# Filler matmuls in the attention loop to keep the tensor engine clocked up, with a new zero weight tile and updated constant-setup counts

A Trainium2 kernel in raw Bass, reviewed for correctness before it was run.

## The reference

~~~python
import numpy as np
import jax
import jax.numpy as jnp
def _softmax(x, axis=-1):
    return jax.nn.softmax(x, axis=axis)
def _gelu(x):
    return jax.nn.gelu(x, approximate=True)
def _silu(x):
    return jax.nn.silu(x)
def _sigmoid(x):
    return jax.nn.sigmoid(x)
def _layernorm(x, axis=-1, eps=1e-05):
    m = jnp.mean(x, axis=axis, keepdims=True)
    v = jnp.var(x, axis=axis, keepdims=True)
    return (x - m) / jnp.sqrt(v + eps)
def _scatter_add(tgt, idx, src, axis=0):
    return tgt.at[idx].add(src)
def _segment_sum(src, seg, n):
    return jax.ops.segment_sum(src, seg, n)
kernel_name = 'mk_flamingo_gated_d2_seqx_r8_328ff1'
def setup_inputs(seed: int=0):
    np.random.seed(seed)
    _w = jnp.asarray
    def _rec_inputs():
        import jax
        import jax.numpy as jnp
        _rk = jax.random.key(seed)
        x = -0.0002928 + 1 * jax.random.normal(jax.random.fold_in(_rk, 1), (1, 1024, 128), jnp.float32)
        _lenS = 1024 - jax.random.randint(jax.random.fold_in(_rk, 7), (1,), 0, max(1, 1024 // 4) + 1, jnp.int32)
        _lenS2 = 6404 - jax.random.randint(jax.random.fold_in(_rk, 8), (1,), 0, max(1, 6404 // 4) + 1, jnp.int32)
        _ctx_1024P = jax.random.normal(jax.random.fold_in(_rk, 11), (1, 16, 128), jnp.float32)
        _ctx_1024c = jax.random.dirichlet(jax.random.fold_in(_rk, 511), 0.3 * jnp.ones((16,), jnp.float32), (1, 6404))
        _ctx_1024t = jnp.einsum('bsk,bkd->bsd', _ctx_1024c, _ctx_1024P)
        _ctx_1024t = _ctx_1024t * jax.lax.rsqrt(jnp.mean(jnp.square(_ctx_1024t)) + 1e-12) * 0.953939
        ctx_1024 = -1.39393e-06 + 0.999914 * (_ctx_1024t + 0.3 * jax.random.normal(jax.random.fold_in(_rk, 611), (1, 6404, 128), jnp.float32))
        _validS = jnp.arange(1024)[None, :] < _lenS[:, None]
        _validS2 = jnp.arange(6404)[None, :] < _lenS2[:, None]
        _causal = jnp.tril(jnp.ones((1024, 1024), dtype=bool))
        mask_Bx1xSxS2_bf1 = jnp.ones((1, 1, 1024, 6404), dtype=bool)
        _g = jax.random.normal(jax.random.fold_in(_rk, 9001), (2, 2), jnp.float32)
        _g = jnp.sign(_g) * jnp.maximum(jnp.abs(_g), 1.0) + (_g == 0) * 1.0
        g_xattn = _g[0]
        g_ffn = _g[1]
        return (x, ctx_1024, mask_Bx1xSxS2_bf1, g_xattn, g_ffn)
    x, ctx_1024, mask_Bx1xSxS2_bf1, g_xattn, g_ffn = _rec_inputs()
    def _L0_xattn_setup():
        import jax, jax.numpy as jnp
        import numpy as np
        N_HEADS = 16
        key = jax.random.key(seed)
        ks = jax.random.split(key, 8)
        B, Tq, Tkv, C = (2, 256, 256, 128)
        std = 0.02
        return {'q': jax.random.normal(ks[0], (B, Tq, C), jnp.float32), 'k': jax.random.normal(ks[1], (B, Tkv, C), jnp.float32), 'v': jax.random.normal(ks[2], (B, Tkv, C), jnp.float32), 'Wq': jax.random.normal(ks[3], (C, C), jnp.float32) * std, 'bq': jnp.zeros((C,), jnp.float32), 'Wk': jax.random.normal(ks[4], (C, C), jnp.float32) * std, 'bk': jnp.zeros((C,), jnp.float32), 'Wv': jax.random.normal(ks[5], (C, C), jnp.float32) * std, 'bv': jnp.zeros((C,), jnp.float32), 'Wo': jax.random.normal(ks[6], (C, C), jnp.float32) * std, 'bo': jnp.zeros((C,), jnp.float32)}
    _L0_xattn_all = _L0_xattn_setup()
    _L0_xattn_in = {k: v for k, v in _L0_xattn_all.items() if k in ('Wq', 'bq', 'Wk', 'bk', 'Wv', 'bv', 'Wo', 'bo')}
    del _L0_xattn_all
    def _L0_ffn_setup():
        import jax, jax.numpy as jnp
        import numpy as np
        B, N, D, E, MULT = (4, 256, 128, 8, 4)
        F = D * MULT
        def _top2_gate(xn, Wg):
            logits = jnp.einsum('bnd,ed->bne', xn, Wg)
            probs = jax.nn.softmax(logits, axis=-1)
            top1 = jnp.argmax(probs, axis=-1)
            t1v = jnp.take_along_axis(probs, top1[..., None], axis=-1)[..., 0]
            masked = jnp.where(jax.nn.one_hot(top1, probs.shape[-1], dtype=bool), -jnp.inf, probs)
            top2 = jnp.argmax(masked, axis=-1)
            t2v = jnp.take_along_axis(masked, top2[..., None], axis=-1)[..., 0]
            denom = t1v + t2v + 1e-09
            combine = jnp.stack([t1v / denom, t2v / denom], axis=-1)
            idx = jnp.stack([top1, top2], axis=-1)
            return (combine, idx)
        key = jax.random.key(seed)
        ks = jax.random.split(key, 8)
        s_in = 1.0 / np.sqrt(D)
        s_hid = 1.0 / np.sqrt(F)
        return {'x': jax.random.normal(ks[0], (B, N, D), dtype=jnp.float32), 'gamma': jnp.ones((D,), dtype=jnp.float32), 'beta': jnp.zeros((D,), dtype=jnp.float32), 'Wg': jax.random.normal(ks[1], (E, D), dtype=jnp.float32) * s_in, 'W1': jax.random.normal(ks[2], (E, D, F), dtype=jnp.float32) * s_in, 'b1': jax.random.normal(ks[3], (E, F), dtype=jnp.float32) * 0.01, 'W2': jax.random.normal(ks[4], (E, F, D), dtype=jnp.float32) * s_hid, 'b2': jax.random.normal(ks[5], (E, D), dtype=jnp.float32) * 0.01}
    _L0_ffn_all = _L0_ffn_setup()
    _L0_ffn_in = {k: v for k, v in _L0_ffn_all.items() if k in ('gamma', 'beta', 'Wg', 'W1', 'b1', 'W2', 'b2')}
    del _L0_ffn_all
    def _L1_xattn_setup():
        import jax, jax.numpy as jnp
        import numpy as np
        EMBED = 128
        HEADS = 16
        HEAD_DIM = EMBED // HEADS
        N, S = (4, 256)
        key = jax.random.key(seed)
        ks = jax.random.split(key, 12)
        scale = 1.0 / np.sqrt(EMBED)
        inp = {'values': jax.random.normal(ks[0], (N, S, EMBED), jnp.float32), 'keys': jax.random.normal(ks[1], (N, S, EMBED), jnp.float32), 'queries': jax.random.normal(ks[2], (N, S, EMBED), jnp.float32), 'mask': jnp.ones((N, 1, S, S), dtype=bool), 'Wv': jax.random.normal(ks[3], (EMBED, EMBED), jnp.float32) * scale, 'bv': jnp.zeros((EMBED,), jnp.float32), 'Wk': jax.random.normal(ks[4], (EMBED, EMBED), jnp.float32) * scale, 'bk': jnp.zeros((EMBED,), jnp.float32), 'Wq': jax.random.normal(ks[5], (EMBED, EMBED), jnp.float32) * scale, 'bq': jnp.zeros((EMBED,), jnp.float32), 'Wo': jax.random.normal(ks[6], (EMBED, EMBED), jnp.float32) * scale, 'bo': jnp.zeros((EMBED,), jnp.float32)}
        return inp
    _L1_xattn_all = _L1_xattn_setup()
    _L1_xattn_in = {k: v for k, v in _L1_xattn_all.items() if k in ('Wv', 'bv', 'Wk', 'bk', 'Wq', 'bq', 'Wo', 'bo')}
    del _L1_xattn_all
    def _L1_ffn_setup():
        import jax, jax.numpy as jnp
        import numpy as np
        D = 128
        H = 256
        E = 8
        K = 2
        B, T = (4, 256)
        key = jax.random.key(seed)
        ks = jax.random.split(key, 7)
        s = 0.02
        return {'x': jax.random.normal(ks[0], (B, T, D), dtype=jnp.float32), 'W1': jax.random.normal(ks[1], (E, D, 2 * H), dtype=jnp.float32) * s, 'b1': jnp.zeros((E, 2 * H), dtype=jnp.float32), 'W2': jax.random.normal(ks[2], (E, H, D), dtype=jnp.float32) * s, 'b2': jnp.zeros((E, D), dtype=jnp.float32), 'Wr': jax.random.normal(ks[3], (D, E), dtype=jnp.float32) * s, 'br': jnp.zeros((E,), dtype=jnp.float32)}
    _L1_ffn_all = _L1_ffn_setup()
    _L1_ffn_in = {k: v for k, v in _L1_ffn_all.items() if k in ('W1', 'b1', 'W2', 'b2', 'Wr', 'br')}
    del _L1_ffn_all
    return {'x': x, 'ctx_1024': ctx_1024, 'mask_Bx1xSxS2_bf1': mask_Bx1xSxS2_bf1, 'g_xattn': g_xattn, 'g_ffn': g_ffn, 'L0_xattn_Wq': _L0_xattn_in['Wq'], 'L0_xattn_bq': _L0_xattn_in['bq'], 'L0_xattn_Wk': _L0_xattn_in['Wk'], 'L0_xattn_bk': _L0_xattn_in['bk'], 'L0_xattn_Wv': _L0_xattn_in['Wv'], 'L0_xattn_bv': _L0_xattn_in['bv'], 'L0_xattn_Wo': _L0_xattn_in['Wo'], 'L0_xattn_bo': _L0_xattn_in['bo'], 'L0_ffn_gamma': _L0_ffn_in['gamma'], 'L0_ffn_beta': _L0_ffn_in['beta'], 'L0_ffn_Wg': _L0_ffn_in['Wg'], 'L0_ffn_W1': _L0_ffn_in['W1'], 'L0_ffn_b1': _L0_ffn_in['b1'], 'L0_ffn_W2': _L0_ffn_in['W2'], 'L0_ffn_b2': _L0_ffn_in['b2'], 'L1_xattn_Wv': _L1_xattn_in['Wv'], 'L1_xattn_bv': _L1_xattn_in['bv'], 'L1_xattn_Wk': _L1_xattn_in['Wk'], 'L1_xattn_bk': _L1_xattn_in['bk'], 'L1_xattn_Wq': _L1_xattn_in['Wq'], 'L1_xattn_bq': _L1_xattn_in['bq'], 'L1_xattn_Wo': _L1_xattn_in['Wo'], 'L1_xattn_bo': _L1_xattn_in['bo'], 'L1_ffn_W1': _L1_ffn_in['W1'], 'L1_ffn_b1': _L1_ffn_in['b1'], 'L1_ffn_W2': _L1_ffn_in['W2'], 'L1_ffn_b2': _L1_ffn_in['b2'], 'L1_ffn_Wr': _L1_ffn_in['Wr'], 'L1_ffn_br': _L1_ffn_in['br']}
def reference(x, ctx_1024, mask_Bx1xSxS2_bf1, g_xattn, g_ffn, L0_xattn_Wq, L0_xattn_bq, L0_xattn_Wk, L0_xattn_bk, L0_xattn_Wv, L0_xattn_bv, L0_xattn_Wo, L0_xattn_bo, L0_ffn_gamma, L0_ffn_beta, L0_ffn_Wg, L0_ffn_W1, L0_ffn_b1, L0_ffn_W2, L0_ffn_b2, L1_xattn_Wv, L1_xattn_bv, L1_xattn_Wk, L1_xattn_bk, L1_xattn_Wq, L1_xattn_bq, L1_xattn_Wo, L1_xattn_bo, L1_ffn_W1, L1_ffn_b1, L1_ffn_W2, L1_ffn_b2, L1_ffn_Wr, L1_ffn_br):
    import jax
    import jax.numpy as jnp
    def _L0_xattn_ref(q, k, v, Wq, bq, Wk, bk, Wv, bv, Wo, bo):
        import jax, jax.numpy as jnp
        import numpy as np
        N_HEADS = 16
        b, t, c = q.shape
        h = N_HEADS
        d = c // h
        scale = d ** (-0.5)
        qh = (q @ Wq.T + bq).reshape(b, t, h, d).transpose(0, 2, 1, 3)
        kh = (k @ Wk.T + bk).reshape(b, -1, h, d).transpose(0, 2, 1, 3)
        vh = (v @ Wv.T + bv).reshape(b, -1, h, d).transpose(0, 2, 1, 3)
        attn = jnp.einsum('bhtd,bhsd->bhts', qh, kh) * scale
        attn = jax.nn.softmax(attn, axis=-1)
        out = jnp.einsum('bhts,bhsd->bhtd', attn, vh)
        out = out.transpose(0, 2, 1, 3).reshape(b, t, c)
        return out @ Wo.T + bo
    def _L0_ffn_ref(x, gamma, beta, Wg, W1, b1, W2, b2):
        import jax, jax.numpy as jnp
        import numpy as np
        B, N, D, E, MULT = (4, 256, 128, 8, 4)
        F = D * MULT
        def _top2_gate(xn, Wg):
            logits = jnp.einsum('bnd,ed->bne', xn, Wg)
            probs = jax.nn.softmax(logits, axis=-1)
            top1 = jnp.argmax(probs, axis=-1)
            t1v = jnp.take_along_axis(probs, top1[..., None], axis=-1)[..., 0]
            masked = jnp.where(jax.nn.one_hot(top1, probs.shape[-1], dtype=bool), -jnp.inf, probs)
            top2 = jnp.argmax(masked, axis=-1)
            t2v = jnp.take_along_axis(masked, top2[..., None], axis=-1)[..., 0]
            denom = t1v + t2v + 1e-09
            combine = jnp.stack([t1v / denom, t2v / denom], axis=-1)
            idx = jnp.stack([top1, top2], axis=-1)
            return (combine, idx)
        residual = x
        mu = jnp.mean(x, axis=-1, keepdims=True)
        var = jnp.mean(jnp.square(x - mu), axis=-1, keepdims=True)
        xn = (x - mu) / jnp.sqrt(var + 1e-05) * gamma + beta
        combine, idx = _top2_gate(xn, Wg)
        n_expert = Wg.shape[0]
        onehot = jax.nn.one_hot(idx, n_expert, dtype=x.dtype)
        gates = jnp.einsum('bns,bnse->ebn', combine, onehot)
        def body(acc, params):
            w1, b1e, w2, b2e, g = params
            h = jax.nn.gelu(jnp.einsum('bnd,df->bnf', xn, w1) + b1e, approximate=True)
            y = jnp.einsum('bnf,fd->bnd', h, w2) + b2e
            return (acc + g[..., None] * y, None)
        out, _ = jax.lax.scan(body, jnp.zeros_like(x), (W1, b1, W2, b2, gates))
        return residual + out
    def _L1_xattn_ref(values, keys, queries, mask, Wv, bv, Wk, bk, Wq, bq, Wo, bo):
        import jax, jax.numpy as jnp
        import numpy as np
        EMBED = 128
        HEADS = 16
        HEAD_DIM = EMBED // HEADS
        N, S = (4, 256)
        n, q_len = (queries.shape[0], queries.shape[1])
        v = (values @ Wv.T + bv).reshape(n, -1, HEADS, HEAD_DIM)
        k = (keys @ Wk.T + bk).reshape(n, -1, HEADS, HEAD_DIM)
        q = (queries @ Wq.T + bq).reshape(n, -1, HEADS, HEAD_DIM)
        energy = jnp.einsum('nqhd,nkhd->nhqk', q, k)
        energy = jnp.where(mask, energy, jnp.float32(-1e+20))
        attn = jax.nn.softmax(energy / np.sqrt(HEAD_DIM), axis=-1)
        out = jnp.einsum('nhqk,nkhd->nqhd', attn, v).reshape(n, q_len, EMBED)
        return out @ Wo.T + bo
    def _L1_ffn_ref(x, W1, b1, W2, b2, Wr, br):
        import jax, jax.numpy as jnp
        import numpy as np
        D = 128
        H = 256
        E = 8
        K = 2
        B, T = (4, 256)
        Bb, Tt, Dd = x.shape
        xf = x.reshape(-1, Dd)
        logits = xf @ Wr + br
        topk_val, topk_idx = jax.lax.top_k(logits, K)
        scores = jax.nn.softmax(topk_val, axis=-1)
        h = jnp.einsum('nd,edh->enh', xf, W1) + b1[:, None, :]
        a, g = jnp.split(h, 2, axis=-1)
        act = jax.nn.silu(a) * g
        out_e = jnp.einsum('enh,ehd->end', act, W2) + b2[:, None, :]
        out_ne = out_e.transpose(1, 0, 2)
        gathered = jnp.take_along_axis(out_ne, topk_idx[:, :, None], axis=1)
        out = jnp.sum(gathered * scores[:, :, None], axis=1)
        return out.reshape(Bb, Tt, Dd)
    x = x + jnp.tanh(g_xattn[0]) * _L0_xattn_ref(_layernorm(x, axis=-1), ctx_1024, ctx_1024, L0_xattn_Wq, L0_xattn_bq, L0_xattn_Wk, L0_xattn_bk, L0_xattn_Wv, L0_xattn_bv, L0_xattn_Wo, L0_xattn_bo)
    x = x + jnp.tanh(g_ffn[0]) * _L0_ffn_ref(_layernorm(x, axis=-1), L0_ffn_gamma, L0_ffn_beta, L0_ffn_Wg, L0_ffn_W1, L0_ffn_b1, L0_ffn_W2, L0_ffn_b2)
    x = x + jnp.tanh(g_xattn[1]) * _L1_xattn_ref(ctx_1024, ctx_1024, _layernorm(x, axis=-1), mask_Bx1xSxS2_bf1, L1_xattn_Wv, L1_xattn_bv, L1_xattn_Wk, L1_xattn_bk, L1_xattn_Wq, L1_xattn_bq, L1_xattn_Wo, L1_xattn_bo)
    x = x + jnp.tanh(g_ffn[1]) * _L1_ffn_ref(_layernorm(x, axis=-1), L1_ffn_W1, L1_ffn_b1, L1_ffn_W2, L1_ffn_b2, L1_ffn_Wr, L1_ffn_br)
    return x
_drawn_inputs = setup_inputs
def setup_inputs(seed=0):
    import zlib
    import numpy as np
    out = dict(_drawn_inputs(seed))
    spreads = {'g_ffn': (-1.0, 0.6),
     'L0_xattn_bq': (0.0, 0.8),
     'L0_xattn_bk': (0.0, 2.0),
     'L0_xattn_bv': (0.0, 0.1),
     'L0_xattn_bo': (0.0, 0.1),
     'L0_ffn_gamma': (1.0, 0.2),
     'L0_ffn_beta': (0.0, 0.1),
     'L1_xattn_bv': (0.0, 0.1),
     'L1_xattn_bk': (0.0, 2.0),
     'L1_xattn_bq': (0.0, 0.1),
     'L1_xattn_bo': (0.0, 0.1),
     'L1_ffn_b1': (0.0, 0.8),
     'L1_ffn_b2': (0.0, 0.331),
     'L1_ffn_br': (0.0, 0.1)}
    factors = {'L0_xattn_Wq': 8.0,
     'L0_xattn_Wk': 8.0,
     'L0_ffn_b1': 6.533,
     'L0_ffn_b2': 4.78,
     'L1_ffn_W1': 6.642,
     'L1_ffn_W2': 6.313}
    for name, (base, spread) in spreads.items():
        noise = np.random.default_rng([zlib.crc32(name.encode()), seed]).standard_normal(out[name].shape)
        drawn = base * np.exp(spread * noise) if base else spread * noise
        out[name] = jnp.asarray(drawn.astype(out[name].dtype))
    for name, factor in factors.items():
        out[name] = (out[name] * factor).astype(out[name].dtype)
    return out
~~~

## The kernel before

This version passed the check below.

Parts that the change does not touch are left out, as marked.

~~~python
from contextlib import ExitStack
import concourse.bass as bass
import numpy as np
from concourse import mybir
F32 = mybir.dt.float32
F32R = mybir.dt.float32r
BF16 = mybir.dt.bfloat16
F8 = mybir.dt.float8e5
U8 = mybir.dt.uint8
U16 = mybir.dt.uint16
I32 = mybir.dt.int32
ALU = mybir.AluOpType
ACT = mybir.ActivationFunctionType
AX = mybir.AxisListType
P = 128
C = 128
H = 16
HD = C // H
TQ = 1024
TK = 6404
QT = TQ // P
NFULL = TK // P
TAIL = TK - NFULL * P
NT = NFULL + 1
HALF = 512
E = 8
FF = 512
EPS = 1e-5
SCALE = float(HD) ** -0.5
MASKED = -1e20
PARTS = 2
KR = PARTS * PARTS * HD
ROWS_MAX = KR + 1
ROWS_EXP = KR + 3
HB = 64
KW = NT * P
KRING = 2
QRING = 3
VW = HD + 1
QG = 4
QGW = TQ // QG
KST = 3
PSLOTS = 6
EB = 3
LAG = 2
WARM = 5
KCH = -(-TK // HALF)
NPAIR = HALF // P
NU = KCH * NPAIR
AHEAD = 8
OUT_AT = 4
ROWS_AT = 47
K_GROUPS = [(0, 3), (3, 6), (6, 9), (9, KCH)]
def max_units(h):
    seq = [("max", h + 1, j) for j in range(AHEAD, NU)] if h + 1 < H else []
    seq += [("max", h + 2, j) for j in range(AHEAD)] if h + 2 < H else []
    if h:
        seq.insert(min(OUT_AT, len(seq)), ("out", h - 1, 0))
    steps = [[] for _ in range(NT)]
    for i, unit in enumerate(seq):
        steps[max(i * NT // max(len(seq), NT), OUT_AT if unit[0] == "out" else 0)].append(unit)
    return steps
FIRST_UNITS = [("max", 0, j) for j in range(NU)] + [("max", 1, j) for j in range(AHEAD)]
UNITS = FIRST_UNITS + [u for h in range(H) for step in max_units(h) for u in step] + [("out", H - 1, 0)]
UNIT_AT = {u: n for n, u in enumerate(UNITS)}
def score_units(h):
    steps = [[("score", h, 2 * t), ("score", h, 2 * t + 1)] for t in range(NT)]
    if h + 1 < H:
        steps[ROWS_AT].append(("rows", h + 1, 0))
    return steps
SCORES = [("rows", 0, 0)] + [u for h in range(H) for step in score_units(h) for u in step]
SCORE_AT = {u: n for n, u in enumerate(SCORES)}
MCH = 5
def width(t):
    return P if t < NFULL else TAIL
def block_kernel(nc, a, out):
    with ExitStack() as ctx:
        def sb(name, shape, dt=F32):
            return ctx.enter_context(nc.sbuf_tensor(name, shape, dt))
        sems = {}
        def sem(name):
            if name not in sems:
                sems[name] = ctx.enter_context(nc.semaphore(name))
            return sems[name]
        k_parts = [nc.dram_tensor(f"k_parts{l}", [C, PARTS, TK], F32, kind="Internal").ap() for l in range(2)]
        q_parts = [nc.dram_tensor(f"q_parts{l}", [C, PARTS, TQ], F32, kind="Internal").ap() for l in range(2)]
        gate_rows = [nc.dram_tensor(f"gate_rows{l}", [E, TQ], F32, kind="Internal").ap() for l in range(2)]
        ps = ctx.enter_context(nc.psum_tensor("ps", [P, 8, HALF], F32))
        def flat3(t):
            return t[:, :, :].rearrange("p a b -> p (a b)")
        ctx_t = sb("ctx_t", [P, TK])
# ... lines 92 to 95 left out
        gate_bc = k_ring[:, 0:E * TQ].bitcast(F32).rearrange("p (e q) -> p e q", e=E)
        v_all = sb("v_all", [P, NT, H, VW])
        probs = sb("probs", [P, PSLOTS, TQ])
        mask_stage = [flat3(probs)[:, n * MCH * TQ // 4:(n + 1) * MCH * TQ // 4].bitcast(U8) for n in range(2)]
        mask_junk = flat3(probs)[:, 3 * TQ:3 * TQ + MCH * TQ // 4].bitcast(BF16)
        h_ring = probs[:, 0:2, :].rearrange("p a (b c) -> p (a b) c", b=2)
        hg_ring = probs[:, 2:6, :].rearrange("p a (b c) -> p (a b) c", b=2)
        big = sb("big", [P, NT * TQ // 4])
        w1_0 = big[:, 0:E * FF].rearrange("p (e f) -> p e f", e=E)
        w2_0 = big[:, E * FF:2 * E * FF].rearrange("p (e t d) -> p e t d", e=E, t=4)
        mask_n = big[:, :].bitcast(F8).rearrange("p (t q) -> p t q", t=NT)
        spare = big[:, 2 * E * FF:]
        k_st = [of[:, 0:KST * PARTS * HALF].bitcast(F32R).rearrange("p (a b w) -> p a b w", a=KST, b=PARTS)
                for of in (flat3(probs)[:, 2 * TQ:], spare)]
        gate_t = spare[0:E, KST * PARTS * HALF:KST * PARTS * HALF + TQ]
        q_st = flat3(probs)[:, 0:2 * PARTS * HALF].bitcast(F32R).rearrange("p (a b w) -> p a b w", a=2, b=PARTS)
        x_t = spare[:, 0:TQ]
        y_t = probs[:, 1, :]
        x_n = y_t.rearrange("p (t c) -> p t c", c=C)
        x_sb = sb("x_sb", [P, QT, C])
        o_all = sb("o_all", [P, QT, C])
        x_ln = flat3(o_all).rearrange("p (t c) -> p t c", c=C)
        o_raw = sb("o_raw", [P, QGW])
        m_part = sb("m_part", [P, 2, 2, NPAIR, KCH])
        m_neg = sb("m_neg", [P, 2, NPAIR])
        m_pad = sb("m_pad", [P, NPAIR, P])
        r_den = sb("r_den", [P, QT])
        w_att = sb("w_att", [P, 2, 4, C])
        b_col = sb("b_col", [P, 2, 2])
        b_row = sb("b_row", [P, 2, 2, C])
        gb_row = sb("gb_row", [P, 2, C])
        w_gate = sb("w_gate", [P, 2, E])
        br_row = sb("br_row", [P, E])
        b1_col = sb("b1_col", [P, 2, E * 4])
        b2_sb = sb("b2_sb", [E, 2, C])
        g_raw = sb("g_raw", [P, 4])
        g_tanh = sb("g_tanh", [P, 4])
        ident_f = sb("ident_f", [P, P])
        neg_i = sb("neg_i", [P, P], BF16)
        ones_f = sb("ones_f", [P, 1])
        rank = sb("rank", [P, E])
        st = sb("st", [P, QT, 6])
        mv = sb("mv", [P, QT, 2])
        var_e = sb("var_e", [P, QT])
        std = sb("std", [P, QT])
        r_std = sb("r_std", [P, QT])
        ga_at = (KST * PARTS * HALF) + TQ
        ga = spare[:, ga_at:ga_at + 6 * QT * E].rearrange("p (n t e) -> p n t e", n=6, t=QT)
        gs = spare[:, ga_at + 6 * QT * E:ga_at + 6 * QT * E + 6 * QT].rearrange("p (n t) -> p n t", n=6)
        m_sum = sb("m_sum", [P, NFULL // MCH + 1])
        m_tot = sb("m_tot", [P, 1])
        flag_f = sb("flag_f", [1, 1])
        flag = sb("flag", [1, 1], I32)
        def mx(slot):
            return ps[:, 2 * slot:2 * slot + 2, :]
        def e_bank(unit):
            return 4 + SCORE_AT[unit] % EB
        def flat(ap):
            return ap.rearrange("p a b -> p (a b)")
        NCH = -(-TK // HALF)
        chunk_w = [min(HALF, TK - HALF * c) for c in range(NCH)]
        CTX_CHUNKS = [(0, 2 * HALF), (2 * HALF, 6 * HALF), (6 * HALF, TK)]
        ATT_IN, SMALL_IN = 8 * 16, 16 * 9
        K_IN, Q_IN = 4 * 16, 4 * 16
        RING_SET = 4 + 2 * KRING, 6 + 2 * KRING
        def attention_weights(eng, l):
            for w in "kqvo":
                eng.dma_start(w_att[:, l, "qkvo".index(w), :], a[f"w{w}{l}"]).then_inc(sem(f"att_w_in{l}"), 16)
# ... lines 164 to 173 left out
        def _(sp):
# ... lines 175 to 260 left out
            def load_heads(l):
                for h in range(KRING, H):
                    if h >= QRING:
                        sp.wait_ge(sem(f"scored{l}"), SCORE_AT["score", h - QRING, 2 * NT - 1] + 1)
                        load_queries(l, h)
                    for g, (_, c1) in enumerate(K_GROUPS):
                        tile = min(4 * c1, NT) - 1
                        sp.wait_ge(sem(f"scored{l}"), SCORE_AT["score", h - KRING, 2 * tile + 1] + 1)
                        load_keys(l, h, g)
# ... lines 270 to 296 left out
            sp.wait_ge(sem("out_stored"), 16)
        @block.gpsimd
        def _(pool):
            chain = [0]
            def link(ins):
                chain[0] += 1
                ins.then_inc(sem("pool_chain"), 1)
                pool.wait_ge(sem("pool_chain"), chain[0])
            def set_ring(l):
                wide = E * TQ if l else KRING * KW
                if l:
                    pool.wait_ge(sem("gated0"), 2 * E * 4)
                cleared = []
                if l == 0:
                    cleared += [k_ring[row:row + 32, off + TK:off + KW] for row in (0, HB) for off in range(0, KRING * KW, KW)]
                    cleared += [q_ring[row:row + 32, :] for row in (KR, HB + KR)]
                for n, part in enumerate(cleared):
                    nc.gpsimd.memset(part.bitcast(F32), 0.0).then_inc(sem("ring_set"), 1)
                    pool.wait_ge(sem("ring_set"), n + 1)
                for n, row in enumerate((KR, HB + KR)):
                    nc.gpsimd.memset(k_ring[row:row + 32, 0:wide].bitcast(F32), 1.0).then_inc(sem("ring_set"), 1)
                    pool.wait_ge(sem("ring_set"), RING_SET[l] - 1 + n)
            def constants():
                link(nc.gpsimd.memset(ident_f[:, :], 0.0))
                nc.gpsimd.affine_select(out=ident_f[:, :], in_=ident_f[:, :], compare_op=ALU.not_equal, fill=1.0,
                                        base=0, pattern=[[-1, P]], channel_multiplier=1).then_inc(sem("ident"), 1)
                pool.wait_ge(sem("ident"), 1)
                set_ring(0)
                for e in range(E):
                    nc.gpsimd.memset(rank[:, e:e + 1], float(E - e)).then_inc(sem("rank"), 1)
                nc.gpsimd.memset(ones_f[:, :], 1.0).then_inc(sem("rank"), 1)
                nc.gpsimd.memset(m_pad[:, :, :], 0.0).then_inc(sem("rank"), 1)
                nc.gpsimd.tensor_scalar(neg_i[:, :], ident_f[:, :], MASKED, 0.0, ALU.mult, ALU.add).then_inc(sem("rank"), 1)
                pool.wait_ge(sem("rank"), E + 3)
            constants()
            set_ring(1)
        @block.scalar
        def _(act):
            A = nc.scalar.activation
            def project_k():
                for c in range(NCH):
                    w = chunk_w[c]
                    act.wait_ge(sem("k_proj0"), c + 1)
                    if c >= KST:
                        act.wait_ge(sem(f"k_stored0_{c % KST}"), 16 * (c // KST))
                    A(k_st[0][:, c % KST, 0, 0:w], ps[:, c % 2, 0:w], ACT.Identity, bias=b_col[:, 0, 1:2]).then_inc(sem("k_evac0"), 1)
            def set_v(c):
                n = min(4, NFULL - 4 * c)
                act.wait_ge(sem("v_proj0"), c + 1)
                bank = ps[:, 4 + c % 4, :].rearrange("p (t h d) -> p t h d", t=4, h=H)
                A(v_all[:, 4 * c:4 * c + n, :, 0:HD], bank[:, 0:n], ACT.Identity).then_inc(sem("v_set0"), 1)
                if c == NCH - 1:
                    act.wait_ge(sem("v_init"), 2)
                    A(v_all[0:TAIL, NFULL:NT, :, 0:HD], bank[0:TAIL, n:n + 1], ACT.Identity).then_inc(sem("v_set0"), 1)
            def std_of(tag):
                act.wait_ge(sem(f"var_{tag}"), 1)
                A(std[:, :], var_e[:, :], ACT.Sqrt).then_inc(sem(f"std_{tag}"), 1)
            def turned(tag, bank, dst):
                for half in range(2):
                    act.wait_ge(sem(f"turned_{tag}"), half + 1)
                    A(dst[:, HALF * half:HALF * half + HALF], ps[:, bank + half, :], ACT.Identity).then_inc(sem(f"copied_{tag}"), 1)
            def project_q(l):
# ... lines 359 to 369 left out
            def evacuate(l, h):
                act.wait_ge(sem(f"pv_done{l}"), (h + 1) * NT)
                if h:
                    act.wait_ge(sem(f"mx_filled{l}"), UNIT_AT["out", h - 1, 0] + 1)
                A(o_raw[:, :], ps[:, 7, 0:QGW], ACT.Identity).then_inc(sem(f"o_raw{l}"), 1)
            def set_rows(l, unit):
                _, h, _ = unit
# ... lines 377 to 382 left out
            def exp_unit(l, unit):
                _, h, u = unit
                t, half = u // 2, u % 2
                k, n = width(t), h * NT + t
                if half == 0 and n >= PSLOTS:
                    act.wait_ge(sem(f"pv_done{l}"), n - PSLOTS + 1)
                act.wait_ge(sem(f"scored{l}"), SCORE_AT[unit] + 1)
                A(probs[0:k, n % PSLOTS, HALF * half:HALF * half + HALF], ps[0:k, e_bank(unit), :], ACT.Exp,
                  scale=SCALE).then_inc(sem(f"exp_done{l}"), 1)
            def exp_all(l):
# ... lines 393 to 468 left out
        def _(dve):
            V = nc.vector
# ... lines 471 to 502 left out
            def next_keys_values():
                dve.wait_ge(sem("att_w_in1"), ATT_IN)
                for c in range(NCH):
# ... lines 506 to 514 left out
                    dve.wait_ge(sem("v_proj1"), c + 1)
                    dve.wait_ge(sem("pv_done0"), min((H - 1) * NT + 4 * c + 4, H * NT))
                    bank = ps[:, 2 + c % 2, :].rearrange("p (t h d) -> p t h d", t=4, h=H)
                    V.tensor_copy(v_all[:, 4 * c:4 * c + n, :, 0:HD], bank[:, 0:n]).then_inc(sem("v_set1"), 1)
                    if c == NCH - 1:
                        V.tensor_copy(v_all[0:TAIL, NFULL:NT, :, 0:HD], bank[0:TAIL, n:n + 1]).then_inc(sem("v_set1"), 1)
            def queries(l):
                for half in range(2):
                    dve.wait_ge(sem(f"q_evac{l}"), half + 1)
                    low_half(q_st[:, half, :, :], ps[:, 6 + half, :], b_col[:, l, 0:1], HALF).then_inc(sem(f"q_split{l}"), 1)
            def max_tile(l, n, h, j):
                c, p = j // NPAIR, j % NPAIR
                dve.wait_ge(sem(f"mx_filled{l}"), n + 1)
                V.tensor_reduce(m_part[:, h % 2, :, p, c], mx(n % 2)[:, :, 0:chunk_w[c]], AX.X, ALU.max
                                ).then_inc(sem(f"mx_done{l}"), 1)
            def whole_max(l, h):
                dve.wait_ge(sem(f"mx_done{l}"), UNIT_AT["max", h, NU - 1] + 1)
                V.tensor_reduce(m_neg[:, :, :], m_part[:, h % 2, :, :, :], AX.X, ALU.max, negate=True
                                ).then_inc(sem(f"m_whole{l}"), 1)
                dve.wait_ge(sem(f"m_whole{l}"), h + 1)
                if h:
                    dve.wait_ge(sem(f"scored{l}"), SCORE_AT["rows", h - 1, 0] + 1)
                of = m_neg[:, :, :].rearrange("p a b -> p b a")
                V.tensor_copy(m_pad[:, :, KR + 1:P:HB].bitcast(F32R), of).then_inc(sem(f"m_high{l}"), 1)
                dve.wait_ge(sem(f"m_high{l}"), h + 1)
                V.tensor_tensor(m_pad[:, :, KR + 2:P:HB], of, m_pad[:, :, KR + 1:P:HB], ALU.subtract
                                ).then_inc(sem(f"m_low{l}"), 1)
            def o_norm(l, n, h):
                o = mx(n % 2)[:, 0, 0:2 * P].rearrange("p (c g d) -> p c g d", c=2, g=QG)
                dve.wait_ge(sem(f"mx_filled{l}"), n + 1)
                V.reciprocal(r_den[:, :].rearrange("p (c g) -> p c g", c=2), o[:, :, :, HD]).then_inc(sem(f"r_den{l}"), 1)
                dve.wait_ge(sem(f"r_den{l}"), h + 1)
                V.tensor_tensor(o_all[:, :, h * HD:h * HD + HD].rearrange("p (g c) d -> p c g d", c=2), o[:, :, :, 0:HD],
                                r_den[:, :].rearrange("p (c g o) -> p c g o", c=2, o=1).broadcast_to([P, 2, QG, HD]),
                                ALU.mult).then_inc(sem(f"mx_done{l}"), 1)
            def maxima(l):
                dve.wait_ge(sem("rank"), E + 3)
                for n, (kind, h, j) in enumerate(UNITS[:-1]):
                    if kind == "out":
                        o_norm(l, n, h)
                    else:
                        max_tile(l, n, h, j)
                        if j == NU - 1:
                            whole_max(l, h)
                if l == 0:
                    next_keys_values()
                    total_mask()
                def add_bias(c0, c1):
                    V.tensor_tensor(o_all[:, :, c0:c1], o_all[:, :, c0:c1],
                                    b_row[:, l, 0:1, c0:c1].broadcast_to([P, QT, c1 - c0]), ALU.add
                                    ).then_inc(sem(f"o_biased{l}"), 1)
                dve.wait_ge(sem(f"mx_done{l}"), len(UNITS) - 1)
                add_bias(0, C - HD)
                o_norm(l, len(UNITS) - 1, H - 1)
                dve.wait_ge(sem(f"mx_done{l}"), len(UNITS))
                add_bias(C - HD, C)
            def attention_out(l):
                dve.wait_ge(sem("g_tanh"), 1)
                dve.wait_ge(sem(f"o_proj{l}"), 2)
                bias = b_row[:, l, 1:2, :].broadcast_to([P, QT, C])
                V.tensor_tensor(x_ln[:, :, :], flat(ps[:, 2:4, :]).rearrange("p (t c) -> p t c", c=C), bias, ALU.add
                                ).then_inc(sem(f"att_added{l}"), 1)
                dve.wait_ge(sem(f"att_added{l}"), 1)
                link(V.scalar_tensor_tensor(out=flat(x_sb), in0=flat(x_ln), scalar=g_tanh[:, l:l + 1], in1=flat(x_sb),
                                            op0=ALU.mult, op1=ALU.add))
            def total_mask():
                n = NFULL // MCH
                dve.wait_ge(sem("mask_summed"), n + 1)
                link(V.tensor_scalar(m_sum[:, 0:n], m_sum[:, 0:n], -257.0 * MCH * TQ / 2, None, ALU.add))
                link(V.tensor_scalar(m_sum[0:TAIL, n:n + 1], m_sum[0:TAIL, n:n + 1], -257.0 * TQ / 2, None, ALU.add))
                link(V.tensor_reduce(m_tot[:, :], m_sum[:, 0:n], AX.X, ALU.add))
                V.tensor_tensor(m_tot[0:TAIL, :], m_tot[0:TAIL, :], m_sum[0:TAIL, n:n + 1], ALU.add).then_inc(sem("mask_tot"), 1)
            def set_flag():
                dve.wait_ge(sem("mask_all"), 1)
                link(V.tensor_scalar(flag_f[:, :], ps[0:1, 7, 0:1], -0.5, None, ALU.is_lt))
                V.tensor_copy(flag[:, :], flag_f[:, :]).then_inc(sem("flag_ready"), 1)
            def top_two(l):
                logit, prob, tmp, one1, gate, one2 = (ga[:, n, :, :] for n in range(6))
                def spread(n):
                    return gs[:, n, :].rearrange("p (t o) -> p t o", o=1).broadcast_to([P, QT, E])
                rank_b = rank[:, :].rearrange("p (o e) -> p o e", o=1).broadcast_to([P, QT, E])
                raw = ps[:, 7, 0:QT * E].rearrange("p (t e) -> p t e", e=E)
                dve.wait_ge(sem(f"logits{l}"), 1)
                dve.wait_ge(sem("rank"), E + 3)
                if l:
                    link(V.tensor_tensor(tmp, raw, br_row[:, :].rearrange("p (o e) -> p o e", o=1).broadcast_to([P, QT, E]), ALU.add))
                else:
                    link(V.tensor_copy(tmp, raw))
                link(V.tensor_reduce(gs[:, 0, :], tmp, AX.X, ALU.max))
                V.tensor_tensor(logit, tmp, spread(0), ALU.subtract).then_inc(sem(f"gate_in{l}"), 1)
                dve.wait_ge(sem(f"gate_exp{l}"), 1)
                pick, low = tmp, -3e38
                if l == 0:
                    link(V.tensor_reduce(gs[:, 1, :], prob, AX.X, ALU.add))
                    link(V.reciprocal(gs[:, 2, :], gs[:, 1, :]))
                    link(V.tensor_tensor(prob, prob, spread(2), ALU.mult))
                    pick, low = prob, -4.0
                def first_best(values, one, n):
                    link(V.tensor_reduce(gs[:, n, :], values, AX.X, ALU.max))
                    link(V.tensor_tensor(one, values, spread(n), ALU.is_equal))
                    link(V.tensor_tensor(one, one, rank_b, ALU.mult))
                    link(V.tensor_reduce(gs[:, n, :], one, AX.X, ALU.max))
                    link(V.tensor_tensor(one, rank_b, spread(n), ALU.is_equal))
                def value_at(one, n):
                    link(V.tensor_tensor(gate, prob, one, ALU.mult))
                    link(V.tensor_reduce(gs[:, n, :], gate, AX.X, ALU.add))
                first_best(pick, one1, 3)
                value_at(one1, 4)
                link(V.scalar_tensor_tensor(out=tmp, in0=one1, scalar=low, in1=pick, op0=ALU.mult, op1=ALU.add))
                first_best(tmp, one2, 3)
                value_at(one2, 5)
                link(V.tensor_tensor(gs[:, 0, :], gs[:, 4, :], gs[:, 5, :], ALU.add))
# ... lines 627 to 668 left out
            def turn_mask():
                dve.wait_ge(sem("flag_ready"), 1)
                with dve.If(dve.value_load(flag[0:1, 0:1], min_val=0, max_val=1) > 0):
                    V.memset(big[:, NFULL * TQ // 4:], 0.0).then_inc(sem("mask_tail"), 1)
                    for c in range(NFULL // MCH + 1):
# ... lines 674 to 676 left out
                        V.tensor_scalar(mask_n[0:rows, c * MCH:c * MCH + n, :],
                                        mask_stage[0][0:rows, 0:n * TQ].rearrange("p (t q) -> p t q", t=n), -1.0, 1.0,
                                        ALU.mult, ALU.add, saturate=False).then_inc(sem("mask_turned"), 1)
                with dve.Else():
                    dve.nop()
            V.memset(v_all[:, :, :, HD:VW], 1.0).then_inc(sem("v_init"), 1)
            V.memset(v_all[:, NFULL:NT, :, 0:HD], 0.0).then_inc(sem("v_init"), 1)
            dve.wait_ge(sem("x_in"), 16)
            layer_norm("q0", x_sb, x_n, "xn_q0")
# ... lines 686 to 709 left out
        def _(pe):
            def keys(l, c):
# ... lines 712 to 718 left out
                pe.matmul(ps[:, c % 2, 0:w], w_att[:, l, 1, :], ctx_t[:, HALF * c:HALF * c + w],
                          start=True, stop=True).then_inc(sem(f"k_proj{l}"), 1)
            def values(l, c, bank, banks):
                if c >= banks:
                    pe.wait_ge(sem(f"v_set{l}"), c - banks + 1)
                for t in range(4 * c, min(4 * c + 4, NT)):
                    mm = pe.matmul(ps[0:width(t), bank + c % banks, P * (t % 4):P * (t % 4) + P],
                                   ctx_t[:, P * t:P * t + width(t)], w_att[:, l, 2, :], start=True, stop=True)
                mm.then_inc(sem(f"v_proj{l}"), 1)
            def turn(tag, src, bank, after, n):
# ... lines 729 to 734 left out
            def queries(l):
                turn(f"q{l}", lambda t: x_n[:, t, :], 4, f"xn_q{l}", QT)
                for half in range(2):
                    pe.wait_ge(sem(f"copied_q{l}"), half + 1)
                    pe.matmul(ps[:, 6 + half, :], w_att[:, l, 0, :], x_t[:, HALF * half:HALF * half + HALF],
                              start=True, stop=True).then_inc(sem(f"q_proj{l}"), 1)
            def score(l, unit, masked):
                kind, h, u = unit
# ... lines 743 to 757 left out
                if masked:
                    pe.matmul(bank, neg_i[:, :], mask_n[:, t, HALF * half:HALF * half + HALF], start=True, stop=False)
                pe.matmul(bank, k_ring[row:row + ROWS_EXP, koff:koff + P], q_ring[row:row + ROWS_EXP, qoff:qoff + HALF],
                          start=not masked, stop=True).then_inc(sem(f"scored{l}"), 1)
            def max_tile(l, n, h, j, masked):
                c, p = j // NPAIR, j % NPAIR
# ... lines 764 to 769 left out
                for half in range(2):
                    row, bank = HB * half, mx(n % 2)[:, half, :]
                    if masked:
                        for t in range(4 * c, min(4 * c + 4, NT)):
                            at = P * (t - 4 * c)
                            pe.matmul(bank[:, at:at + width(t)], mask_n[:, t, HALF * half + P * p:HALF * half + P * p + P],
                                      neg_i[:, 0:width(t)], start=(t == 4 * c), stop=False)
                    mm = pe.matmul(bank[:, 0:w], q_ring[row:row + ROWS_MAX, qoff:qoff + P], k_ring[row:row + ROWS_MAX, koff:koff + w],
                                   start=not masked, stop=True)
                mm.then_inc(sem(f"mx_filled{l}"), 1)
            def turn_out(l, n, h):
                pe.wait_ge(sem(f"o_raw{l}"), h + 1)
                for c in range(2):
                    mm = pe.transpose(mx(n % 2)[:, 0, P * c:P * c + P], o_raw[:, P * c:P * c + P], ident_f[:, :])
                mm.then_inc(sem(f"mx_filled{l}"), 1)
            def m_unit(l, unit, masked):
                kind, h, j = unit
                n = UNIT_AT[unit]
                if n >= 2:
                    pe.wait_ge(sem(f"mx_done{l}"), n - 1)
                if kind == "out":
                    turn_out(l, n, h)
                else:
                    max_tile(l, n, h, j, masked)
            def weigh(l, h, t):
                k, n = width(t), h * NT + t
                if t == 0 and h:
                    pe.wait_ge(sem(f"o_raw{l}"), h)
                pe.wait_ge(sem(f"exp_done{l}"), SCORE_AT["score", h, 2 * t + 1] + 1)
                for g in range(QG):
                    mm = pe.matmul(ps[32 * g:32 * g + VW, 7, 0:QGW], v_all[0:k, t, h, :], probs[0:k, n % PSLOTS, QGW * g:QGW * g + QGW],
                                   start=(t == 0), stop=(t == NT - 1))
                mm.then_inc(sem(f"pv_done{l}"), 1)
            def next_layer(c):
                if c == 0:
                    pe.wait_ge(sem("att_w_in1"), ATT_IN)
                    pe.wait_ge(sem("mx_done0"), len(UNITS) - 1)
                keys(1, c)
                values(1, c, 2, 2)
            def warm(bank):
                pe.matmul(ps[:, bank, :], neg_i[:, :], flat3(probs)[:, 0:HALF // 2].bitcast(BF16), start=True, stop=True)
            def attention(l, masked):
                for i, unit in enumerate(FIRST_UNITS):
                    m_unit(l, unit, masked)
                    if i >= NU + 3:
                        for n in range(WARM):
                            warm(5 + n % 2)
                    if l == 0 and i % 4 == 3 and i // 4 < NCH:
                        values(0, i // 4, 4, 4)
                    if i == NU + 2:
                        if l == 0:
                            pe.wait_ge(sem("v_set0"), NCH + 1)
                            pe.wait_ge(sem("v_init"), 2)
                        for at in range(0, QGW, P):
                            pe.matmul(ps[:, 7, at:at + P], ident_f[:, :], ident_f[:, :], start=True, stop=True)
                        score(l, ("rows", 0, 0), masked)
                for h in range(H):
                    for t, (units, scores) in enumerate(zip(max_units(h), score_units(h))):
                        for unit in scores:
                            score(l, unit, masked)
                        for unit in units:
                            m_unit(l, unit, masked)
                        if l == 0 and h == H - 1 and t >= 4 + LAG and (t - LAG) % 4 == 0:
                            next_layer((t - LAG) // 4 - 1)
                        n = h * NT + t - LAG
                        if n >= 0:
                            weigh(l, n // NT, n % NT)
                for t in range(NT - LAG, NT):
                    weigh(l, H - 1, t)
                if l == 0:
                    next_layer(NCH - 1)
                    pe.wait_ge(sem("k_split1"), NCH)
                    pe.wait_ge(sem("v_set1"), NCH + 1)
                m_unit(l, UNITS[-1], masked)
            def attention_out(l):
                turn(f"o{l}", lambda t: o_all[:, t, :], 0, f"o_biased{l}", 2)
                for t in range(QT):
                    if t % 4 == 0:
                        pe.wait_ge(sem(f"copied_o{l}"), t // 4 + 1)
                    mm = pe.matmul(ps[:, 2 + t // 4, P * (t % 4):P * (t % 4) + P], x_t[:, P * t:P * t + P], w_att[:, l, 3, :],
                                   start=True, stop=True)
                    if t % 4 == 3:
                        mm.then_inc(sem(f"o_proj{l}"), 1)
            def gating(l):
                turn(f"f{l}", lambda t: x_n[:, t, :], 0, f"xn_f{l}", (1, QT)[l])
                pe.wait_ge(sem("small_in"), SMALL_IN)
                for t in range(QT):
                    if t % 4 == 0:
                        pe.wait_ge(sem(f"copied_f{l}"), t // 4 + 1)
                    mm = pe.matmul(ps[:, 7, E * t:E * t + E], x_t[:, P * t:P * t + P], w_gate[:, l, :], start=True, stop=True)
                mm.then_inc(sem(f"logits{l}"), 1)
            def turn_gates(l):
                pe.wait_ge(sem(f"gates{l}"), 1)
                for t in range(QT):
                    mm = pe.transpose(ps[0:E, 6 + t // 4, P * (t % 4):P * (t % 4) + P], ga[:, 4, t, :], ident_f[:, :])
                mm.then_inc(sem(f"gate_turned{l}"), 1)
            def experts(l):
                w1, w2, nd = (w1_0, w2_0, 4) if l == 0 else (w1_1, w2_1, 2)
                pe.wait_ge(sem(f"experts_in{l}"), 32)
                def up(u):
                    e, half = u // 2, u % 2
                    for t in range(4):
# ... lines 872 to 878 left out
                        pe.matmul(ps[:, t, :], w1[:, e, P * t:P * t + P], x_t[:, HALF * half:HALF * half + HALF],
                                  start=True, stop=True).then_inc(sem(f"hidden{l}"), 1)
                def down(u):
                    e, half = u // 2, u % 2
                    for t in range(nd):
                        n = nd * u + t
                        pe.wait_ge(sem(f"gated{l}"), n + 1)
                        mm = pe.matmul(ps[:, 4 + half, :], w2[:, e, t, :], hg_ring[:, n % 8, :],
                                       start=(e == 0 and t == 0), stop=False)
                        mm.then_inc(sem(f"down{l}"), 1)
                for u in range(2 * E):
                    up(u)
                    if u == 0:
                        turn_gates(l)
                    if u:
                        down(u - 1)
                down(2 * E - 1)
                pe.wait_ge(sem(f"gate_t{l}"), 1)
                for half in range(2):
                    mm = pe.matmul(ps[:, 4 + half, :], b2_sb[:, l, :], gate_t[:, HALF * half:HALF * half + HALF],
                                   start=False, stop=True)
                    mm.then_inc(sem(f"y_sum{l}"), 1)
            def y_out(l):
                for t in range(QT):
                    if t % 4 == 0:
                        pe.wait_ge(sem(f"y_t{l}"), t // 4 + 1)
                    mm = pe.transpose(ps[:, t // 4, P * (t % 4):P * (t % 4) + P], y_t[:, P * t:P * t + P], ident_f[:, :])
                    if t % 4 == 3:
                        mm.then_inc(sem(f"turned_y{l}"), 1)
            pe.wait_ge(sem("ident"), 1)
            pe.wait_ge(sem("att_w_in0"), ATT_IN)
            queries(0)
            for c in range(NCH):
                keys(0, c)
            attention(0, False)
            pe.wait_ge(sem("mask_tot"), 1)
            pe.wait_ge(sem("rank"), E + 3)
            pe.matmul(ps[0:1, 7, 0:1], m_tot[:, :], ones_f[:, :], start=True, stop=True).then_inc(sem("mask_all"), 1)
            attention_out(0)
            gating(0)
            experts(0)
            y_out(0)
            queries(1)
            pe.wait_ge(sem("flag_ready"), 1)
            with pe.If(pe.value_load(flag[0:1, 0:1], min_val=0, max_val=1) > 0):
                pe.wait_ge(sem("mask_turned"), NFULL // MCH + 1)
                attention(1, True)
            with pe.Else():
                attention(1, False)
            attention_out(1)
            gating(1)
            experts(1)
            y_out(1)
def kernel(x, ctx_1024, mask_Bx1xSxS2_bf1, g_xattn, g_ffn, **w):
    import concourse.bacc as bacc
    from concourse.bass_utils import run_bass_kernel_spmd
    nc = bacc.Bacc("TRN2", target_bir_lowering=False, num_devices=1)
    lay = np.ascontiguousarray
    arrays = {
        "x": lay(np.asarray(x).reshape(TQ, C)),
        "ctx_t": lay(np.asarray(ctx_1024).reshape(TK, C).T),
        "mask_t": lay(np.asarray(mask_Bx1xSxS2_bf1).reshape(TQ, TK).view(np.uint8).T),
        "g_xattn": lay(g_xattn), "g_ffn": lay(g_ffn),
        "gamma": lay(w["L0_ffn_gamma"]), "beta": lay(w["L0_ffn_beta"]), "br": lay(w["L1_ffn_br"]),
        "w_gate0": lay(np.asarray(w["L0_ffn_Wg"]).T), "w_gate1": lay(w["L1_ffn_Wr"]),
# ... lines 944 to 954 left out
    args = {n[3:]: nc.dram_tensor(n, v.shape, mybir.dt.from_np(v.dtype), kind="ExternalInput").ap() for n, v in arrays.items()}
    out = nc.dram_tensor("out", [TQ, C], F32, kind="ExternalOutput").ap()
# ... lines 957 to 960 left out
~~~

## The change

The attention loop leaves the tensor engine waiting on the exponentials, which lets its clock gate throttle back. The change adds `keep_warm`, four small bf16 matmuls after each `weigh` of the step loop except a head's last tile, that multiply a zero weight tile by bytes already resident in `probs`. Their results go to the unused upper half of PSUM bank 7, without `start`, so that the running weighted sum in columns 0:256 is preserved. The zero tile is set on GpSimd with the other constants, and the `rank` counts rise by one to cover it.

~~~diff
--- before.py
+++ after.py
@@ -131,8 +131,9 @@
         g_raw = sb("g_raw", [P, 4])
         g_tanh = sb("g_tanh", [P, 4])
         ident_f = sb("ident_f", [P, P])
         neg_i = sb("neg_i", [P, P], BF16)
+        zeros = sb("zeros", [P, VW + 1], BF16)
         ones_f = sb("ones_f", [P, 1])
         rank = sb("rank", [P, E])
         st = sb("st", [P, QT, 6])
         mv = sb("mv", [P, QT, 2])
@@ -325,10 +326,11 @@
                 for e in range(E):
                     nc.gpsimd.memset(rank[:, e:e + 1], float(E - e)).then_inc(sem("rank"), 1)
                 nc.gpsimd.memset(ones_f[:, :], 1.0).then_inc(sem("rank"), 1)
                 nc.gpsimd.memset(m_pad[:, :, :], 0.0).then_inc(sem("rank"), 1)
+                nc.gpsimd.memset(zeros[:, :], 0.0).then_inc(sem("rank"), 1)
                 nc.gpsimd.tensor_scalar(neg_i[:, :], ident_f[:, :], MASKED, 0.0, ALU.mult, ALU.add).then_inc(sem("rank"), 1)
-                pool.wait_ge(sem("rank"), E + 3)
+                pool.wait_ge(sem("rank"), E + 4)
             constants()
             set_ring(1)
         @block.scalar
         def _(act):
@@ -547,9 +549,9 @@
                 V.tensor_tensor(o_all[:, :, h * HD:h * HD + HD].rearrange("p (g c) d -> p c g d", c=2), o[:, :, :, 0:HD],
                                 r_den[:, :].rearrange("p (c g o) -> p c g o", c=2, o=1).broadcast_to([P, 2, QG, HD]),
                                 ALU.mult).then_inc(sem(f"mx_done{l}"), 1)
             def maxima(l):
-                dve.wait_ge(sem("rank"), E + 3)
+                dve.wait_ge(sem("rank"), E + 4)
                 for n, (kind, h, j) in enumerate(UNITS[:-1]):
                     if kind == "out":
                         o_norm(l, n, h)
                     else:
@@ -594,9 +596,9 @@
                     return gs[:, n, :].rearrange("p (t o) -> p t o", o=1).broadcast_to([P, QT, E])
                 rank_b = rank[:, :].rearrange("p (o e) -> p o e", o=1).broadcast_to([P, QT, E])
                 raw = ps[:, 7, 0:QT * E].rearrange("p (t e) -> p t e", e=E)
                 dve.wait_ge(sem(f"logits{l}"), 1)
-                dve.wait_ge(sem("rank"), E + 3)
+                dve.wait_ge(sem("rank"), E + 4)
                 if l:
                     link(V.tensor_tensor(tmp, raw, br_row[:, :].rearrange("p (o e) -> p o e", o=1).broadcast_to([P, QT, E]), ALU.add))
                 else:
                     link(V.tensor_copy(tmp, raw))
@@ -807,8 +809,12 @@
                 keys(1, c)
                 values(1, c, 2, 2)
             def warm(bank):
                 pe.matmul(ps[:, bank, :], neg_i[:, :], flat3(probs)[:, 0:HALF // 2].bitcast(BF16), start=True, stop=True)
+            def keep_warm():
+                for g in range(QG):
+                    pe.matmul(ps[32 * g:32 * g + VW, 7, QGW:2 * QGW], zeros[:, 0:VW], flat3(probs)[:, 0:QGW // 2].bitcast(BF16),
+                              start=False, stop=True, skip_group_check=True)
             def attention(l, masked):
                 for i, unit in enumerate(FIRST_UNITS):
                     m_unit(l, unit, masked)
                     if i >= NU + 3:
@@ -833,8 +839,10 @@
                             next_layer((t - LAG) // 4 - 1)
                         n = h * NT + t - LAG
                         if n >= 0:
                             weigh(l, n // NT, n % NT)
+                            if n % NT < NT - 1:
+                                keep_warm()
                 for t in range(NT - LAG, NT):
                     weigh(l, H - 1, t)
                 if l == 0:
                     next_layer(NCH - 1)
@@ -911,9 +919,9 @@
             for c in range(NCH):
                 keys(0, c)
             attention(0, False)
             pe.wait_ge(sem("mask_tot"), 1)
-            pe.wait_ge(sem("rank"), E + 3)
+            pe.wait_ge(sem("rank"), E + 4)
             pe.matmul(ps[0:1, 7, 0:1], m_tot[:, :], ones_f[:, :], start=True, stop=True).then_inc(sem("mask_all"), 1)
             attention_out(0)
             gating(0)
             experts(0)
~~~

## The check

The check is the build for the chip, then a run in the instruction-level simulator with its race detector on. The run must end, and the outputs must be finite and agree with the reference within bounds. The ways it can end:

A. it passes
B. a data race: two accesses to the same memory (SBUF, PSUM or DRAM) that nothing orders, a PSUM bank conflict among them
C. a semaphore race: a wait that different increments can meet, or an increment or clear that is not ordered with a wait and can change what the wait sees
D. deadlock or hang: instructions wait on each other for ever, whether the build finds the cycle, the simulator stops, or the run times out
E. NaN or inf turns up in an output or on the way
F. wrong values: finite, but they differ from the reference by more than the check allows
G. a read of memory that was never written or still holds another tile's data, or an access out of bounds
H. the build refuses the kernel: no space, an operand or instruction that the hardware rules do not allow, or a check of the builder such as low-precision accumulation
I. the chip stops the program with an error

## The review, before the run

**Moving operand of `keep_warm` (highest risk).** It reads `flat3(probs)[:, 0:QGW // 2]`, which is `probs[:, 0, 0:128]`: slot 0 of the live exponential ring. ScalarE writes that slot with `A(probs[0:k, n % PSLOTS, HALF * half:...` for every tile with n % 6 == 0. The older `warm` reads the same place, but only among `FIRST_UNITS`, before that layer's exponentials start.

Take head 0, tile 6, score unit 12 (half 0, columns 0:512).
- **What holds the write:** `exp_unit` waits for `pv_done >= 6 - 6 + 1 = 1` and for `scored` of unit 12. PE issues that score at the start of step t = 6.
- **Fillers after tiles 0 to 3 (t = 2 to 5):** they precede score 12 in PE order, so they are safe.
- **Filler after tile 4 (t = 6):** it follows scores 12 and 13. `weigh(4)` waits only for the exponential of unit 9. Score 13 has index 14 and reuses bank 6 from index 11, so bank reuse should demand no more than the exponential of unit 10. That wait is in the omitted lines, but three score banks make it the natural bound.
- **Filler after tile 5 (t = 7):** score 15 needs the exponential of unit 12, so it is ordered.
- **Filler after tile 6:** `weigh(6)` waits for unit 13, so it is ordered.

This leaves the filler after tile 4 reading slot 0 while ScalarE may write tile 6 there. The slot's guard, `pv_done`, is incremented by `weigh`, and the wait for 1 covers only what PE issued up to `weigh(0)`. `keep_warm` increments nothing and waits for nothing. The pattern repeats at later multiples of six. Zero weights make the value irrelevant, but the two accesses are still unordered.

**Non-finite operands.** `probs` holds full fp32 exponentials. Viewed as bf16, about one low half in 256 has an all-ones exponent. Zero times inf or NaN is NaN, so columns 256:512 of bank 7 can hold NaN from the first filler on. `evacuate` reads only `ps[:, 7, 0:QGW]`, and later users of the upper half begin with a fresh write, so the output stays clean. A simulator that checks every matmul would stop here, before tile 6.

**PSUM bank 7, PE against ScalarE.** `evacuate` runs after `pv_done >= (h + 1) * NT`. The guard `n % NT < NT - 1` drops the filler after a head's last tile. The next write, `weigh(h+1, 0)`, waits for `o_raw`. Safe.

**Written bits.** The Trainium skill's PSUM page says a `first_mm` matmul clears the bits of the whole bank over its quadrants. `keep_warm` uses `start=False`, so it clears nothing in columns 0:256. Its own columns were cleared by `weigh` at t == 0, so the first filler overwrites. `skip_group_check=True` covers the interleaved group. Safe.

**`rank` counts.** There are 8 memsets of `rank`, then `ones_f`, `m_pad`, `zeros` and `neg_i`: 12 = E + 4. All four visible waits were raised. Safe.

**`zeros` before its first read.** PE has no direct `rank` wait before `attention(0, ...)`. DVE waits for E + 4 at the head of `maxima`, and PE waits for `mx_done` from unit 2. That is the path `neg_i` already relied on. Safe.

**Shapes and space.** Weights [128, 9] and moving [128, 256] bf16 give [9, 256] fp32 at partitions 0, 32, 64 and 96, the same placement as `weigh`. Slot 0 is fully written by tile 0 before the first filler. The tile adds 20 bytes per partition.

**Deadlock.** The fillers add no wait.

**Least trusted place:** the `flat3(probs)[:, 0:QGW // 2]` operand in `keep_warm`.

Chances: A 9%, B 74%, C 2%, D 1%, E 9%, F 1%, G 1%, H 3%, I 0%.

Forecast: B.

## The result

The version produced NaN or inf.

~~~text
NonfiniteError: probs has 64 nan elements, 0.1953125%
~~~

## The repair

A later version passed the same check. Against the failing version:

~~~diff
--- before.py
+++ after.py
@@ -806,19 +806,19 @@
                 if c == 0:
                     pe.wait_ge(sem("att_w_in1"), ATT_IN)
                     pe.wait_ge(sem("mx_done0"), len(UNITS) - 1)
                 keys(1, c)
                 values(1, c, 2, 2)
             def warm(bank):
                 pe.matmul(ps[:, bank, :], neg_i[:, :], flat3(probs)[:, 0:HALF // 2].bitcast(BF16), start=True, stop=True)
             def keep_warm():
                 for g in range(QG):
-                    pe.matmul(ps[32 * g:32 * g + VW, 7, QGW:2 * QGW], zeros[:, 0:VW], flat3(probs)[:, 0:QGW // 2].bitcast(BF16),
+                    pe.matmul(ps[32 * g:32 * g + VW, 7, QGW:2 * QGW], zeros[:, 0:VW], neg_i[:, :].rearrange("p (o q) -> p o q", o=1).broadcast_to([P, 2, P]),
                               start=False, stop=True, skip_group_check=True)
             def attention(l, masked):
                 for i, unit in enumerate(FIRST_UNITS):
                     m_unit(l, unit, masked)
                     if i >= NU + 3:
                         for n in range(WARM):
                             warm(5 + n % 2)
                     if l == 0 and i % 4 == 3 and i // 4 < NCH:
                         values(0, i // 4, 4, 4)
~~~

## Why

The fault is the moving operand of `keep_warm`: `flat3(probs)[:, 0:QGW // 2].bitcast(BF16)`.

`QGW` is 1024 // 4 = 256. The slice is therefore 128 fp32 columns of `probs` slot 0, and the bitcast turns them into 256 bf16 columns on 128 partitions. That is 32768 elements, and 64 / 32768 is 0.1953125%, the exact figure in `NonfiniteError: probs has 64 nan elements, 0.1953125%`. That fits the operand as the filler reads it. One full-tile `weigh` operand also has 32768 elements, but it is read as fp32 exponentials, and `weigh` is unchanged in the passing version. The older `warm` reads `0:HALF // 2`, which is 512 bf16 columns or 65536 elements; 64 of those would be half that percentage.

The number 64 also fits the data. Slot 0 holds fp32 exponentials, written by `A(probs[0:k, n % PSLOTS, ...], ..., ACT.Exp, ...)` with no bf16 or `F32R` view. Each word splits into two bf16 values.
- **High half:** it carries the sign and exponent of a finite number, so it is finite.
- **Low half:** it is sixteen low mantissa bits. If they are about uniform, one pattern in 256 has all eight exponent bits set, and nearly all of those are NaN.
- **Total:** 16384 low halves / 256 = 64.

In code order the first filler comes in head 0 at t = 2. There n = 0 * NT + 2 - LAG = 0, and `if n % NT < NT - 1` holds. `weigh(l, 0, 0)` has already waited for both halves of tile 0's exponentials, so the slot is full of such words. With about 64 expected, this filler should already trip the check. The message itself names no trip.

Zero weights do not help. The finding is on the operand `probs`, and zero times NaN is not zero in any case.

The repair changes only that operand, to `neg_i[:, :].rearrange("p (o q) -> p o q", o=1).broadcast_to([P, 2, P])`. `neg_i` is true bf16, holding `MASKED` on the diagonal and 0 elsewhere, all finite. Reading it twice keeps 256 moving columns, so the output shape is the same. It is written once, among the constants, so the fillers also stop reading a ring slot that ScalarE rewrites. This cures the fault rather than silencing a check.

The `zeros` tile, the raised `rank` counts, `start=False`, `skip_group_check=True` and the last-tile guard are unchanged in the passing version and have no part in the failure.

Three things stay open. The review's unordered read of slot 0 (filler after tile 4 against tile 6's exponentials) was not reported; the run ended on the NaN, and the score-bank waits that bear on it are omitted. It is also not shown whether the filler's result in PSUM would have been flagged. Last, `warm` makes the same kind of view and passed before and after. By the visible lines, in layer 1 on the path without a mask, it runs while slot 0 holds the `F32R` query parts of `q_st`; that their low bits are clear would explain this for that layer, but no printed line says so.

## On a chip

By the code, the NaN itself would probably do no harm to the output: a moving column feeds only its own output column, the fillers write columns 256:512 of bank 7, `evacuate` reads `ps[:, 7, 0:QGW]`, and the later visible writers of the upper half, other than the fillers, overwrite it. The Trainium skill's PSUM page has a matmul add or overwrite element by element, which supports this. No chip run is shown.

## The review in hindsight

The review named the cause and chose another letter. Under "Non-finite operands" it worked out "about one low half in 256 has an all-ones exponent" and "Zero times inf or NaN is NaN", then gave E 9% and B 74%.

The step that seems to have gone wrong is "so the output stays clean" being allowed to decide. Case E also covers NaN "on the way", so a clean output closes nothing. The review even wrote that a checking simulator "would stop here, before tile 6". By its own trace the NaN stands in the operand of the first filler, at t = 2, while the race needs tile 6's exponentials, whose scores are issued only at t = 6. The question was which failure comes first, and for a simulator that checks operands that ordering pointed to E.

It left open whether the simulator inspects operands. It rightly noted that `warm` runs before that layer's exponentials start, but used this only for the race and not for the likely reason `warm` passed with the same kind of view. Two visible lines bear on that: `q_st` is bitcast to `F32R`, while the exponentials are written as plain fp32. Comparing what slot 0 holds at each use would have shown that the precedent need not carry over. The race trace was not disproved; no run reached a verdict on it.

## What to carry to other kernels

When a filler or dummy instruction borrows live memory under a narrower dtype, ask what bit patterns that view holds at the moment of the read: the low half of a full-precision fp32 word, seen as bf16, is NaN about once in 256 if its bits are about uniform. Zero weights do not make such an operand safe, because the simulator here rejected the operand itself. Feed dummy work from a finite constant of the right dtype, which also keeps its reads out of the ordering of live buffers; check that the constant's write is ordered before the first such read. An older instruction with the same kind of view proves nothing until the contents at both times are compared.
